# A change to a kernel

A Trainium2 kernel in raw Bass. Each change is traced through the code before it is run; then its result is given, and at the end why.

## The inputs

The reference program's inputs, by name, type and shape:

~~~text
x: float32 [8, 512, 512]
ctx_768: float32 [8, 512, 384]
L0_attn_ln_gamma: float32 [512]
L0_attn_ln_beta: float32 [512]
L0_attn_w_qkv: float32 [512, 3072]
L0_attn_w_out: float32 [1024, 512]
L0_attn_log_temp: float32 [1]
L0_xattn_Wq: float32 [512, 512]
L0_xattn_bq: float32 [512]
L0_xattn_Wk: float32 [384, 512]
L0_xattn_bk: float32 [512]
L0_xattn_Wv: float32 [384, 512]
L0_xattn_bv: float32 [512]
L0_xattn_Wo: float32 [512, 512]
L0_xattn_bo: float32 [512]
L0_ffn_W_fc: float32 [2048, 512]
L0_ffn_b_fc: float32 [2048]
L0_ffn_A_fc: float32 [16, 512]
L0_ffn_B_fc: float32 [2048, 16]
L0_ffn_W_proj: float32 [512, 2048]
L0_ffn_b_proj: float32 [512]
L0_ffn_A_proj: float32 [16, 2048]
L0_ffn_B_proj: float32 [512, 16]
~~~

## The kernel

This version passes the check below. Parts that the changes do not touch are left out, as marked.

~~~python
from contextlib import ExitStack
import numpy as np
import concourse.bass as bass
from concourse import mybir
P = 128
F32, BF16, F16 = mybir.dt.float32, mybir.dt.bfloat16, mybir.dt.float16
I8, I32 = mybir.dt.int8, mybir.dt.int32
ALU = mybir.AluOpType
ACT = mybir.ActivationFunctionType
AX = mybir.AxisListType
ABSMAX = bass.bass_isa.ReduceOp.absmax
NB, T, D = 8, 512, 512
NT, KC = T // P, D // P
H, DH = 16, 64
INNER = H * DH
PAIRS = INNER // P
QKV_UNITS = 2 * PAIRS + 2 * NT
DC, CC = 384, 384 // P
XD = 32
G = P // XD
# ... lines 21 to 25 left out
XSCALE = float(XD) ** -0.5
# ... lines 27 to 30 left out
GROUPS = NB * H // G
# ... lines 32 to 39 left out
class Chain:
    def __init__(self, eng, sem, per, at, base=0):
        self.eng, self.sem, self.per, self.at, self.n, self.base = eng, sem, per, at, 0, base
# ... lines 43 to 45 left out
    def wait(self):
        self.eng.wait_ge(self.sem, self.at * self.per + self.base + self.n)
    def link(self, ins):
        self.step(ins)
        self.wait()
    def end(self):
        assert self.n == self.per, (self.n, self.per)
def decoder(nc, x, ctx_768, g_ln, b_ln, w_qkv, w_out, log_temp, Wq, bq, Wk, bk, Wv, bv, Wo, bo,
# ... lines 54 to 62 left out
    dq_scr = scratch("dq_scr", (NB * H, P, NT, T), I8)
    x1_scr = scratch("x1_scr", (NB, P, NT, D), F32)
    half_scr = [scratch(f"half{n}_scr", (NB * KC, P, T), F16) for n in range(4)]
    v_scr = scratch("v_scr", (NB * KC, P, NT, P), F32)
    oT_scr = scratch("oT_scr", (NB * KC, P, T), F32)
    sums_scr = scratch("sums_scr", (NB * KC, G, T), F32)
    rec_scr = scratch("rec_scr", (NB * KC, G, T), F32)
    x2_scr = scratch("x2_scr", (NB, P, NT, D), F32)
    with ExitStack() as ctx:
        def sb(name, shape, dt):
# ... lines 73 to 79 stand in the diff
            def __init__(self, at=0):
                self.at = at
            def __call__(self, dt, *dims):
                size = {F32: 4, I32: 4, BF16: 2, F16: 2, I8: 1}[dt]
                n = int(np.prod(dims))
                words = (n * size + 3) // 4
                a = arena[:, self.at:self.at + words]
                self.at += words
                assert self.at <= ARENA, self.at
                if dt != F32:
# ... lines 90 to 127 left out
        hi = Carve(ARENA - (24 + 8) * 256)
# ... lines 129 to 133 left out
        dve_step = sem("dve_step")
# ... lines 135 to 137 left out
        def S(name):
            if name not in names:
                names[name] = sem(name)
            return names[name]
# ... lines 142 to 176 left out
        def batches(e, body):
            with e.Fori(0, NB // 2) as j:
                body(j * 2, 0)
                body(j * 2 + 1, 1)
        def batches_peeled(e, body):
            for b in (0, 1):
                body(b, b)
            with e.Fori(1, NB // 2 - 1) as j:
# ... lines 185 to 188 left out
        def through(e, body):
            body(0, 0)
            with e.Fori(0, NB // 2 - 1) as j:
# ... lines 192 to 194 left out
        def is_batch(b, n):
            return isinstance(b, int) and b == n
        def ahead(e, load, store):
            load(0, 0)
            with e.Fori(0, NB // 2 - 1) as j:
# ... lines 200 to 210 left out
        w_parts = Carve(cB.at - KC * 3 * INNER - PAIRS * D)(F32, NB, KC * D)
# ... lines 212 to 221 left out
        assert cB.at <= ARENA - (24 + 8) * 256
# ... lines 223 to 239 left out
        cF = Carve(max(cD.at, cE.at))
# ... lines 241 to 253 left out
        assert cG.at <= ARENA - 8 * 256
        def pair_of_o(n):
            if isinstance(n, int) and n >= NB * PAIRS - PAIRS:
                m = n - (NB * PAIRS - PAIRS)
                return oG_last[:, m, :] if m < PAIRS // 2 else oG[:, n - PAIRS // 2, :]
            return oG[:, n, :] if isinstance(n, int) else oG[:, bass.ds(n, 1), :].rearrange("p a t -> p (a t)")
# ... lines 260 to 265 left out
        cI = Carve(cH.at)
# ... lines 267 to 270 left out
        assert cI.at <= cG.at - KEPT * T
        x1_of = [Carve(at)(F32, NT, D) for at in (NT * INNER // 2, 0, NT * INNER, NT * INNER + NT * D)]
        x1_of[1] = x1_odd
        assert NT * INNER + 2 * NT * D <= cH.at
        cQ = Carve(cG.at - KEPT * T + NB * NT * D)
        x1T = cQ(F32, 2, KC, T)
        q32 = cQ(F32, KC, T)
        q_halves = cQ(F16, 2, 2, KC, T)
        cX = Carve()
# ... lines 280 to 290 stand in the diff
        negX = cX(F32, G, NT)
# ... lines 292 to 298 stand in the diff
        Wf = cJ(F16, KC, F)
        Wp = cJ(F16, FC, D)
        At_f = cJ(F16, KC, P)
        At_p = cJ(F16, FC, P)
        Bt_f = cJ(F16, F)
        Bt_p = cJ(F16, D)
        bp_s = cJ(F32, D)
        x2 = cJ(F32, 2, NT, D)
        at_J = cJ.at
# ... lines 308 to 310 left out
        tS = cJ(F16, 2, T)
        uS = cJ(F16, T)
        gel = cJ(F32, 3, T)
        gh = cJ(F16, 3, T)
        gl = cJ(F16, 3, T)
        cW = Carve(at_J)
        wn = cW(F32, FC * D)
        wnp = wn[:, FC * D // 2:].bitcast(F16)
        wn8 = cW(I8, FC * D)
# ... lines 320 to 326 stand in the diff
        bnat_p = cW(F32, KC, R)
        brep_f = cW(F32, FC, P)
        brep_p = cW(F32, KC, P)
        assert cW.at <= ARENA - 42 * 256
        cK = Carve(ARENA - 42 * 256)
        Wo_s = cK(F32, KC, D)
        bo_s = cK(F32, D)
        oK = cK(F32, 2, KC, T)
        xK = cK(F32, 2, NT, D)
# ... lines 336 to 339 left out
        def _(sp):
# ... lines 341 to 343 left out
            sp.dma_start(ltemp[:, :], log_temp.rearrange("(a b) -> a b", a=1).broadcast_to([P, 1])
                         ).then_inc(const_in, 16)
            def batch_of(a, b):
                return a[b] if isinstance(b, int) else a[bass.ds(b, 1)].rearrange("a s d -> (a s) d")
# ... lines 348 to 359 left out
            sp.dma_start(bv_s, bv.rearrange("(a n) -> a n", a=1).broadcast_to([P, D])).then_inc(S("wI_in"), 16)
# ... lines 361 to 368 left out
            for b in range(NB):
# ... lines 370 to 382 left out
                for o in range(KC):
                    sp.dma_start(v_scr[b * KC + o], vI[:, :, P * o:P * o + P]).then_inc(S("v_stored"), 16)
# ... lines 385 to 403 left out
            def at4(scr, b):
                return scr[b] if isinstance(b, int) else scr[bass.ds(b, 1)].rearrange("a p k t -> p (a k) t")
# ... lines 406 to 410 left out
            def load_hq(b, par):
                sp.wait_ge(S("qkv_mm"), b * DUOS + 1)
                sp.dma_start(hqD[:, par], at4(hq_scr, b)).then_inc(S(f"h_in{par}"), 16)
            def store_qkv(b, par):
                sp.wait_ge(S("qkv_conv"), b * DUOS + 4 + DUOS)
                sp.dma_start(at4(qkv_scr, b), qkvD[:, par]).then_inc(S(f"qkv_stored{par}"), 16)
# ... lines 417 to 420 left out
            def load_pair(b, p):
                sp.wait_ge(S("rs_tile"), (b * H + 2 * p + 2) * NT)
                src = at4(qkv_scr, b)
                sp.dma_start(qE[:, p, :], src[:, p, :]).then_inc(S(f"sc_in{p}"), 16)
                sp.dma_start(kE[:, p, :], src[:, PAIRS + p, :]).then_inc(S(f"sc_in{p}"), 16)
            def store_dq(b, h):
                sp.wait_ge(S("dq_done"), b * (H * NT) + 8 + 4 * h + 4)
                dst = dq_scr[b * H + h] if isinstance(b, int) else dq_scr[bass.ds(b * H + h, 1)].rearrange("a p t j -> p (a t) j")
# ... lines 429 to 431 left out
            with sp.Fori(0, NB - 1) as b:
# ... lines 433 to 441 left out
            def load_dq(b, h):
                sp.wait_ge(S("eG_done"), b * (H * NT) + 4 * h + 4)
                hold(sp)
                src = dq_scr[b * H + h] if isinstance(b, int) else dq_scr[bass.ds(b * H + h, 1)].rearrange("a p t j -> p (a t) j")
                sp.dma_start(dqG[:, h % 4], src).then_inc(S(f"dqG_in{h % 4}"), 16)
            def load_v(b, par):
                sp.wait_ge(S("pvG_mm"), b * H + 1)
                src = at4(qkv_scr, b)[:, 2 * PAIRS:, :]
                sp.dma_start(vG[:, par].rearrange("p t n -> p (t n)"), src.rearrange("p a b -> p (a b)")
# ... lines 451 to 492 left out
            def load_stacks(i, r):
                if not (isinstance(i, int) and i < 4):
                    sp.wait_ge(S("sT_mm"), i * 8 - 24)
                    hold(sp)
                for stack, kind, order in ((Qs, 0, (0, 0, 1, 1)), (Ks, 1, (0, 1, 0, 1))):
                    for q, half in enumerate(order):
                        a = half_scr[2 * kind + half]
                        src = a[i] if isinstance(i, int) else a[bass.ds(i, 1)].rearrange("a p t -> (a p) t")
                        sp.dma_start(stack[XD * q:XD * q + XD, r], src.rearrange("(g d) t -> d g t", g=G)
                                     ).then_inc(S(f"stack_in{r}"), 16)
            def load_v(i, par):
# ... lines 504 to 523 stand in the diff
                sp.dma_start(sums16, spread(sums_scr, i)).then_inc(S("sums16_in"), 16)
            def store_rec(i):
                sp.wait_ge(S("rec_done"), i + 1)
                hold(sp)
                sp.dma_start(spread(rec_scr, i), sums16).then_inc(S("rec_stored"), 16)
            def load_rec(i, par):
                sp.wait_ge(S("rec_stored"), i * 16 + 16)
# ... lines 531 to 537 stand in the diff
            def load_x1(b, par):
                sp.dma_start(xK[:, par], at4(x1_scr, b)).then_inc(S(f"xK_in{par}"), 16)
            def group_dma(i, r):
                known = isinstance(i, int)
                if not (known and i + 4 >= GROUPS):
# ... lines 543 to 558 stand in the diff
            for r in range(P // R):
                sp.dma_start(arep_f[R * r:R * r + R, :], A_fc).then_inc(S("ranks_in"), 16)
                sp.dma_start(arep_p[R * r:R * r + R, :], A_proj).then_inc(S("ranks_in"), 16)
            sp.dma_start(bnat_f, chunk(B_fc)).then_inc(S("ranks_in"), 16)
            sp.dma_start(bnat_p, chunk(B_proj)).then_inc(S("ranks_in"), 16)
            for i in range(4):
                group_dma(i, i)
            with sp.Fori(1, GROUPS // 4 - 1) as j:
                for r in range(4):
                    group_dma(j * 4 + r, r)
            assert cX.at <= X_END
            sp.dma_start(Wo_s, chunk(Wo)).then_inc(S("wI_in"), 16)
            sp.dma_start(bo_s, bo.rearrange("(a n) -> a n", a=1).broadcast_to([P, D])).then_inc(S("wI_in"), 16)
            for b in (0, 1):
                load_values(b, b)
# ... lines 574 to 583 stand in the diff
            def after_batch(b, par):
                sp.wait_ge(S("wo_mm"), b * NT + NT)
                hold(sp)
                load_values(b + 2, par)
                store_x2(b, par)
                sp.wait_ge(S(f"x2_stored{par}"), b * 8 + 32 - 8 * par)
                load_x1(b + 2, par)
            sp.wait_ge(S("wo_mm"), NT)
            with nc.allow_non_contiguous_dma(reason="a column of 2048 numbers"):
                sp.dma_start(bf_s[:, :], col(b_fc)).then_inc(const_in, 16)
            sp.dma_start(bp_s, b_proj.rearrange("(a n) -> a n", a=1).broadcast_to([P, D])).then_inc(const_in, 16)
            with sp.Fori(0, NB // 2 - 1) as j:
                after_batch(j * 2, 0)
                after_batch(j * 2 + 1, 1)
            def load_x2(b, par):
                sp.wait_ge(S(f"out_stored{par}"), b * 8 + 16 - 8 * par)
                sp.dma_start(x2[:, par], at4(x2_scr, b)).then_inc(S(f"x_in{par}"), 16)
            def store_out(b, par):
                sp.wait_ge(S("out_ready"), b + 1)
                dst = out[b] if isinstance(b, int) else out[bass.ds(b, 1)].rearrange("a s d -> (a s) d")
# ... lines 604 to 611 left out
            with sp.Fori(0, NB // 2 - 1) as j:
# ... lines 613 to 621 left out
        def _(pool):
# ... lines 623 to 650 left out
            over_partitions(6, S_WFC, S_WPROJ + 1)
            over_partitions(7, S_ATTN, S_ATTN + 1)
            barrier(pool, 6)
            over_partitions(8, S_O, S_O + 1)
            barrier(pool, 7)
            over_partitions(9, S_Y, S_Y + 1)
            barrier(pool, 8)
            barrier(pool, 9)
            def divide(i, r):
                par = r % 2
# ... lines 661 to 667 stand in the diff
            for i in (GROUPS - 4, GROUPS - 3):
                divide(i, i % 4)
            barrier(pool, 13)
        @block.tensor
        def _(pe):
            mm = nc.tensor.matmul
            pe.wait_ge(const_made, 7)
            def turn_z(b):
                if b:
# ... lines 677 to 694 left out
            def ctx_values(b):
                for t in range(NT):
# ... lines 697 to 699 left out
                    for k in range(CC):
                        last = mm(dst, cxT[:, k, P * t:P * t + P], Wv_s[:, k, :], start=k == 0, stop=k == CC - 1)
                    last.then_inc(S("kv_mm"), 1)
            def ctx_keys(b):
                for o in range(KC):
                    dst = kv_bank(b, CC + NT + o)
                    for k in range(CC):
                        last = mm(dst, Wk_s[:, k, P * o:P * o + P], cxT[:, k, :], start=k == 0, stop=k == CC - 1)
# ... lines 708 to 721 left out
            def qkv_unit(hq, dst, u):
                for k in range(KC):
                    if u < 2 * PAIRS:
                        last = mm(dst, wqkv_q[:, k, P * u:P * u + P], hq[:, k, :],
                                  start=k == 0, stop=k == KC - 1)
                    else:
                        t, n = (u - 2 * PAIRS) // 2, (u - 2 * PAIRS) % 2
                        c0 = 2 * INNER + 512 * n
                        last = mm(dst, hq[:, k, P * t:P * t + P], wqkv_q[:, k, c0:c0 + 512],
# ... lines 731 to 750 left out
            def size_scores(b, par, p, t):
# ... lines 752 to 755 left out
                for n in (0, 1):
                    r = slice(DH * n, DH * n + DH)
                    last = mm(bank[:, 4 + 2 * (t % 2) + n, :], qkvD[r, par, p, P * t:P * t + P],
# ... lines 759 to 768 left out
            with pe.Fori(0, NB // 2 - 1) as j:
# ... lines 770 to 776 left out
            def scores(h, t, dst):
                r = slice(DH * (h % 2), DH * (h % 2) + DH)
                return mm(dst, qE[r, h // 2, P * t:P * t + P], kE[r, h // 2, :], start=True, stop=True)
            with pe.Fori(0, NB) as b:
# ... lines 781 to 796 left out
            def values_of_head(b, par, h):
# ... lines 798 to 802 left out
                for j in range(NT):
                    last = mm(bank[r:r + DH, 4 + (h // 2) % 4, :], vG[:, par, j, DH * (h % H):DH * (h % H) + DH],
# ... lines 805 to 818 left out
            def project(b, par):
                pe.wait_ge(S("ob_ready"), b + 1)
                for t in range(NT):
                    if not (isinstance(b, int) and b < 2):
                        pe.wait_ge(S("y_evac"), b * NT + t + 1 - 2 * NT)
                    for k in range(PAIRS):
                        last = mm(bank[:, 4 * par + t, :], obH[:, par, k, P * t:P * t + P], wout_q[:, k, :],
# ... lines 826 to 839 left out
            def queries(b):
                pe.wait_ge(S("x1T_done"), b * KC + KC)
                for o in range(KC):
                    if b:
                        pe.wait_ge(S("q_evac"), (b - 1) * KC + o + 1)
                    for k in range(KC):
                        last = mm(bank[:, 4 + o, :], Wq_s[:, k, P * o:P * o + P], x1T[:, b % 2, k, :],
# ... lines 847 to 854 left out
            def score_pair(h, r, hs, u, at=0, free=0):
                if not (isinstance(h, int) and h * 2 + u <= free):
                    pe.wait_ge(S("sX_red"), h * 2 + u - free)
                for t in (2 * u, 2 * u + 1):
                    last = mm(bank[:, at + t % 2, :], Qs[:, r, hs, P * t:P * t + P], Ks[:, r, hs, :], start=True, stop=True)
                last.then_inc(S("sX_mm"), 1)
            def key_scores(i, r, c, a):
                if not (isinstance(i, int) and i == 0 and c == 0):
                    pe.wait_ge(S("eX_done"), i * 8 + 2 * c - 1 + a)
                for g in (2 * a, 2 * a + 1):
                    mm(bank[:, 2 + g, :], Ks[:, r, g, P * c:P * c + P], Qs[:, r, g, :], start=True, stop=False)
            def take_max(i, r, c):
# ... lines 867 to 869 left out
                for g in range(G):
                    q = slice(XD * g, XD * g + 3)
                    last = mm(bank[:, 2 + g, :], ones_b[q, :], nmT[q, r % 2, :], start=False, stop=True)
                    if g % 2:
                        last.then_inc(S("sT_mm"), 1)
            def turn_max(i):
                pe.wait_ge(S("nm_ready"), i + 1)
                if not (isinstance(i, int) and i < 2):
                    pe.wait_ge(S("sumS_done"), i - 1)
                hold(pe)
                for t in range(NT):
                    last = nc.tensor.transpose(turned_max[:, P * t:P * t + P], nmp[:, t, :], identb[:, :])
                last.then_inc(S("nmT_mm"), 1)
            def values_of(i, par, k, half):
                c = 2 * (k % 2) + half
                if k < 2:
# ... lines 886 to 899 stand in the diff
            def group(i, r):
                for c in range(NT):
                    scores = not (isinstance(i, int) and i * G + c + LEAD >= NB * H)
                    ahead_h, ahead_r, hs = i * G + c + LEAD, (r + (c + LEAD) // G) % 4, (c + LEAD) % G
                    previous = not (isinstance(i, int) and i == 0)
                    if scores:
                        if hs == 0:
                            pe.wait_ge(S(f"stack_in{ahead_r}"), (i + (c + LEAD) // G) * 32 + 128 - 32 * ahead_r)
                        score_pair(ahead_h, ahead_r, hs, 0)
                    if previous:
                        values_of(i - 1, (r + 1) % 2, c, 0)
                    key_scores(i, r, c, 0)
                    if scores:
                        score_pair(ahead_h, ahead_r, hs, 1)
                    key_scores(i, r, c, 1)
                    if c == NT - 1 and not (isinstance(i, int) and i == GROUPS - 1):
                        turn_max(i + 1)
                    take_max(i, r, c)
                    if previous:
                        values_of(i - 1, (r + 1) % 2, c, 1)
            for h in range(LEAD):
                if h % G == 0:
                    pe.wait_ge(S(f"stack_in{h // G}"), 128)
                for u in (0, 1):
                    score_pair(h, h // G, h % G, u, START_AT[h * 2 + u], 2)
            turn_max(0)
            for i in range(4):
                group(i, i)
            with pe.Fori(1, GROUPS // 4 - 1) as j:
                for r in range(4):
                    group(j * 4 + r, r)
            for i in range(GROUPS - 4, GROUPS):
                group(i, i % 4)
            for k in range(NT):
                for half in (0, 1):
                    values_of(GROUPS - 1, 1, k, half)
            pe.wait_ge(S("wI_in"), 16 * 8)
            pe.wait_ge(S("sX_red"), 2 * NB * H)
            def project_out(b, t):
# ... lines 939 to 943 left out
                for o in range(KC):
                    last = mm(bank[:, u % 5, :], oK[:, b % 2, o, P * t:P * t + P], Wo_s[:, o, :],
# ... lines 946 to 955 left out
            def turn_f32(parts):
                dst = weight_bank()
                for q, src in enumerate(parts):
                    last = nc.tensor.transpose(dst[:, P * q:P * q + P], src, ident[:, :])
                last.then_inc(S("w_turned"), 1)
            def turn_f16(parts):
                dst = weight_bank().bitcast(F16)
                for q, src in enumerate(parts):
                    last = nc.tensor.transpose(dst[:, P * q:P * q + P], src, identh[:, :])
                last.then_inc(S("w_turned"), 1)
            def turn_ranks(n):
                if n == 0:
                    pe.wait_ge(S("ranks_in"), 32 * (P // R + 1))
                if n < 5:
                    src = arep_f if n == 0 else arep_p[:, 512 * (n - 1):512 * n]
                    turn_f32([src[:, P * q:P * q + P] for q in range(KC)])
# ... lines 972 to 993 left out
            for u in range(NB * NT):
                project_out(u // NT, u % NT)
                if u == 4:
                    pe.wait_ge(S("sumS_done"), GROUPS)
                    pe.wait_ge(S("oX_evac"), GROUPS)
# ... lines 999 to 1017 left out
            def ranks(b, par):
                pe.wait_ge(S("xl_done"), b * KC + 2 * KC)
                for k in range(KC):
                    for n, xx in enumerate((xh, xl)):
                        last = mm(bank[:, 7, :], At_f[:, k, :], xx[:, par, k, :], start=k == 0 and n == 0,
                                  stop=k == KC - 1 and n == 1)
                last.then_inc(S("rank_mm"), 1)
            def ffn(b, par):
                pe.wait_ge(S("xl_done"), b * KC + 2 * KC)
                for s in range(FC + 1):
                    if s < FC:
                        pe.wait_ge(S("gel_done"), b * FC + s + 1)
                        dst = bank[:, 4 + s % 2, :]
                        for k in range(KC):
                            for n, xx in enumerate((xh, xl)):
                                mm(dst, Wf[:, k, P * s:P * s + P], xx[:, par, k, :], start=k == 0 and n == 0, stop=False)
                        if s == 0:
                            pe.wait_ge(S("tS_ready"), b + 1)
                        mm(dst, Bt_f[:, P * s:P * s + P], tS[:, par, :], start=False, stop=True).then_inc(S("fc_mm"), 1)
                    if s >= 1:
# ... lines 1038 to 1041 left out
                        for n, gg in enumerate((gh, gl)):
                            for t in range(NT):
                                mm(bank[:, t, :], gg[:, f % 3, P * t:P * t + P], Wp[:, f, :],
                                   start=f == 0 and n == 0, stop=False)
                        mm(bank[:, 6, :], At_p[:, f, :], gh[:, f % 3, :], start=f == 0, stop=False)
                        mm(bank[:, 6, :], At_p[:, f, :], gl[:, f % 3, :], start=False, stop=f == FC - 1
# ... lines 1048 to 1053 left out
                for t in range(NT):
                    mm(bank[:, t, :], uS[:, P * t:P * t + P], Bt_p, start=False, stop=True).then_inc(S("out_mm"), 1)
# ... lines 1056 to 1061 left out
        def _(act):
            A = nc.scalar.activation
# ... lines 1064 to 1068 left out
            def h_out(b):
# ... lines 1070 to 1073 left out
                for k in range(KC):
                    A(hB[:, b % 2, k, :], bank[:, k, :], ACT.Identity, bias=bet[:, k:k + 1], scale=gam[:, k:k + 1]
                      ).then_inc(S("h_ready"), 1)
            def ctx_turned_out(b):
                for n in range(CC):
                    act.wait_ge(S("kv_mm"), b * UNITS_K + n + 1)
                    A(cxT[:, n, :], bank[:, 4 + n % 4, :], ACT.Copy).then_inc(S("kv_evac"), 1)
            def values_kept(b):
                for n in range(CC, CC + NT):
# ... lines 1083 to 1085 left out
                    A(vI[:, n - CC, :], bank[:, 4 + n % 4, :], ACT.Copy).then_inc(S("kv_evac"), 1)
            def keys_kept(b):
                for o in range(KC):
# ... lines 1089 to 1092 left out
                    A(t32[:, o, :], bank[:, 4 + n % 4, :], ACT.Identity, bias=bk16[:, o:o + 1], scale=HALF
# ... lines 1094 to 1105 left out
            def qkv_out(b, par):
                for d in range(DUOS):
                    act.wait_ge(S("qkv_mm"), b * DUOS + DUOS + d + 1)
                    act.wait_ge(S("qkv_conv"), b * DUOS + d + 1)
                    A(q8D[:, 2 * (d % 4):2 * (d % 4) + 2, :], bank[:, 2 * (d % 2):2 * (d % 2) + 2, :], ACT.Identity,
# ... lines 1111 to 1113 left out
            def sums(b, par):
                for h in range(H):
                    act.wait_ge(S("sum_done"), b * H + 4 + h - 1)
                    act.wait_ge(S("negm_ready"), b * H + h + 1)
                    for t in range(NT):
                        c = NT * h + t
                        last = A(e_dump[:, NT * (h % 2) + t, :], dq8[:, h % 4, t, :], ACT.Exp, bias=negm_b[:, par, c:c + 1],
# ... lines 1121 to 1124 left out
            A(log_sum, row_sum[:, :], ACT.Ln).then_inc(S("log_done"), 1)
            act.wait_ge(S("log_done"), 1)
            A(sum_back, log_sum, ACT.Exp, scale=-1.0).then_inc(S("log_done"), 1)
            barrier(act, 6)
            def weigh(b, par):
                for s in range(H):
# ... lines 1131 to 1134 left out
                    for t in range(NT):
                        c = NT * s + t
                        A(eG[:, s % 2, t, :], dqG[:, s % 4, t, :], ACT.Exp, bias=negm_g[:, par, c:c + 1],
# ... lines 1138 to 1140 left out
            for b in range(NB):
                for t in range(NT):
                    act.wait_ge(S("y_mm"), b * NT + t + 1)
                    A(y_of[b][:, t, :], bank[:, 4 * (b % 2) + t, :], ACT.Copy).then_inc(S("y_evac"), 1)
            barrier(act, 8)
            act.wait_ge(S("b16_ready"), 2)
            def x1_turned_out(b):
                for k in range(KC):
# ... lines 1149 to 1151 left out
                    A(x1T[:, b % 2, k, :], bank[:, k, :], ACT.Copy).then_inc(S("x1T_done"), 1)
            def queries_out(b):
                for o in range(KC):
                    act.wait_ge(S("q_mm"), b * KC + o + 1)
                    if b:
                        act.wait_ge(S("split_done"), (NB + b - 1) * KC + o + 1)
                    A(q32[:, o, :], bank[:, 4 + o, :], ACT.Identity, bias=bq16[:, o:o + 1], scale=HALF
                      ).then_inc(S("q_evac"), 1)
            x1_turned_out(0)
            for b in range(NB):
                if b + 1 < NB:
# ... lines 1163 to 1178 stand in the diff
            def group(i, r):
                for c in range(NT):
# ... lines 1181 to 1187 stand in the diff
                        act.wait_ge(S("sT_mm"), i * 8 + 2 * c + a + 1)
                        A(eT[:, r % 2, 2 * a:2 * a + 2, c, :], bank[:, 2 + 2 * a:4 + 2 * a, :], ACT.Exp,
                          scale=XSCALE / HALF ** 2).then_inc(S("eX_done"), 1)
            max_turned(0, 0)
            for i in range(4):
                group(i, i)
            with act.Fori(1, GROUPS // 4 - 1) as j:
                for r in range(4):
                    group(j * 4 + r, r)
# ... lines 1197 to 1203 stand in the diff
                act.dma_start(dst, src).then_inc(S(f"wJ_in{q}"), 16)
            def quantise_weight(n, k):
                for q in range(4):
                    act.wait_ge(S(f"wJ_in{q}"), 16 * n + 16)
                    r = slice(QW * q, QW * q + QW)
                    A(wn8[:, r], wn[:, r], ACT.Identity, scale=inv[:, k:k + 1]).then_inc(S("w8_done"), 1)
            def widen_weight(dst):
                for q in range(4):
                    r = slice(QW * q, QW * q + QW)
                    A(dst[:, r], wn8[:, r], ACT.Copy).then_inc(S("wnh_ready"), 1)
            def moved_by_act(dst, n, f16=False):
                act.wait_ge(S("w_turned"), n + 1)
                src = bank[:, 5 + n % 3, :]
                return A(dst, src.bitcast(F16)[:, 0:512] if f16 else src, ACT.Copy)
            for q in range(KC):
                load_weight(wn[:, QW * q:QW * q + QW].rearrange("p (a d) -> p a d", d=D), chunk(W_fc)[:, KC * q:KC * q + KC, :], q)
            quantise_weight(0, S_WFC)
            for q in range(KC):
# ... lines 1222 to 1228 stand in the diff
            for n in range(5):
                half, full = (Bt_f[:, 512 * n:512 * n + 512], bfull_f[:, 512 * n:512 * n + 512]) if n < 4 else (Bt_p, bfull_p)
                moved_by_act(half, 5 + n)
                moved_by_act(full, 5 + n).then_inc(S("w_moved_act"), 1)
            act.wait_ge(S("w8_done"), 8)
            widen_weight(wnp)
            for n in range(FC):
                moved_by_act(Wf[:, n // 4, 512 * (n % 4):512 * (n % 4) + 512], 10 + n, True).then_inc(S("w_moved_act"), 1)
            for n in range(FC):
                moved_by_act(Wp[:, n, :], 26 + n, True).then_inc(S("w_moved_act"), 1)
            def x2_turned_out(b, k):
# ... lines 1240 to 1243 left out
                A(x2T[:, k, :], bank[:, 7, :], ACT.Copy, scale=HALF).then_inc(S("x2T_done"), 1)
            def hidden(b, par):
                for f in range(FC):
# ... lines 1247 to 1249 left out
                    A(gel[:, f % 3, :], bank[:, 4 + f % 2, :], ACT.Gelu, bias=bf_s[:, f:f + 1],
# ... lines 1251 to 1254 left out
            for k in range(KC):
                act.wait_ge(S("x2_turned"), k + 1)
                A(x2T[:, k, :], bank[:, 5 + (42 + k) % 3, :], ACT.Copy, scale=HALF).then_inc(S("x2T_done"), 1)
# ... lines 1258 to 1260 left out
        def _(dve):
            V = nc.vector
            one = [0]
            def link(ins):
                one[0] += 1
                ins.then_inc(dve_step, 1)
                dve.wait_ge(dve_step, one[0])
            def amax(dst, src, ax=AX.X):
                return V.tensor_reduce(dst, src, ax, ALU.max, apply_absolute_value=True)
            def power_of_two(lo, hi_, src=None):
# ... lines 1271 to 1313 left out
            def norm_moments(ch, src):
                for t in range(NT):
                    ch.step(V.bn_stats(bn6[:, t, :], src[:, t, :]))
# ... lines 1317 to 1331 left out
            def norm_stats(ch, src):
                norm_moments(ch, src)
                norm_factors(ch)
            def normed(dst, src, t):
                return V.tensor_scalar(dst, src, mv[:, t, 0:1], rstd[:, t:t + 1], ALU.subtract, ALU.mult)
# ... lines 1337 to 1418 left out
            def size_qkv(b, par):
                for u in range(QH):
                    dve.wait_ge(S("qkv_sized"), b * QH + u + 1)
                    s = 2 * (u % 4)
                    amax(stats[:, bass.ds(b * QH + u, 1)], bank[:, s:s + 2, :], AX.XY).then_inc(S("qkv_red"), 1)
                    if u == 2:
                        dve.wait_ge(S("part_in"), b * 16 + 16)
                        part = w_parts[:, b, :] if isinstance(b, int) else w_parts[:, bass.ds(b, 1), :].rearrange("p a n -> p (a n)")
                        amax(w_peak[:, bass.ds(b, 1)], part).then_inc(S("part_sized"), 1)
# ... lines 1428 to 1437 left out
            with dve.Fori(0, NB) as b:
                for p in range(PAIRS):
                    for t in range(NT):
                        n = 4 + 2 * (t % 2)
                        dve.wait_ge(S("sc_mm"), b * (PAIRS * NT) + p * NT + t + 1)
                        amax(stats[:, bass.ds(b * (PAIRS * NT) + p * NT + t, 1)], bank[:, n:n + 2, :], AX.XY
# ... lines 1444 to 1452 left out
            link(V.reciprocal(fac[:, C_OFF:C_OFF + 1], fac[:, C_DOTS:C_DOTS + 1]))
# ... lines 1454 to 1456 left out
            def keep_rows(b, par):
                dve.wait_ge(S("sum_done"), b * H + 4 + H)
                dve.wait_ge(S("negm_ready"), b * H + H)
                V.tensor_copy(neg_m[:, bass.ds(b * (H * NT), H * NT)], negm_b[:, par, :])
                V.tensor_copy(row_sum[:, bass.ds(b * (H * NT), H * NT)], sum_b[:, par, :]).then_inc(S("rows_kept"), 1)
# ... lines 1462 to 1490 left out
            link(V.reciprocal(inv[:, both], scale[:, both]))
# ... lines 1492 to 1494 left out
            link(V.reciprocal(row_q[:, :], row_sum[:, :]))
# ... lines 1496 to 1503 left out
            def row_factors(b, par):
                V.tensor_copy(negm_g[:, par, :], neg_m[:, bass.ds(b * (H * NT), H * NT)]).then_inc(S("row_cols"), 1)
# ... lines 1506 to 1514 left out
            def pair_peak(b, p):
                dve.wait_ge(S("oG_evac"), b * PAIRS + 4 + p + 1)
                amax(stats[:, bass.ds(b * PAIRS + p, 1)], pair_of_o(b * PAIRS + p)).then_inc(S("oG_peak"), 1)
# ... lines 1518 to 1551 left out
            def quantise_o(b, par):
                if not is_batch(b, 0):
                    dve.wait_ge(S("ob_ready"), b)
                flat = lambda a: a.rearrange("p a t -> p (a t)")
                if is_batch(b, NB - 1):
                    n = PAIRS // 2 * T
                    V.tensor_scalar(o8H[:, 0:n], flat(oG_last), fac[:, C_O:C_O + 1], FLOOR, ALU.mult, ALU.add)
                    last = V.tensor_scalar(o8H[:, n:2 * n], flat(oG[:, KEPT - PAIRS // 2:KEPT, :]), fac[:, C_O:C_O + 1], FLOOR,
                                           ALU.mult, ALU.add)
                else:
                    src = oG[:, b * PAIRS:b * PAIRS + PAIRS, :] if isinstance(b, int) else oG[:, bass.ds(b * PAIRS, PAIRS), :]
                    last = V.tensor_scalar(o8H, flat(src), fac[:, C_O:C_O + 1], FLOOR, ALU.mult, ALU.add)
# ... lines 1564 to 1596 left out
                for o in range(KC):
                    dve.wait_ge(S("q_evac"), b * KC + o + 1)
                    ch.link(V.tensor_copy(q_halves[:, b % 2, 0, o, :], q32[:, o, :]))
                    V.tensor_tensor(q_halves[:, b % 2, 1, o, :], q32[:, o, :], q_halves[:, b % 2, 0, o, :], ALU.subtract
                                    ).then_inc(S("split_done"), 1)
                ch.end()
            for b in (0, 1):
                residual_norm(b)
            for b in range(NB):
                if b + 2 < NB:
# ... lines 1607 to 1613 stand in the diff
            def max_pair(h, mp, hs, u, at=0):
                dve.wait_ge(S("sX_mm"), h * 2 + u + 1)
                V.tensor_reduce(mxX[:, mp, hs, 2 * u:2 * u + 2], bank[:, at:at + 2, :], AX.X, ALU.max).then_inc(S("sX_red"), 1)
            def split_max(i, mp, first, second):
                ch = Chain(dve, S("nm_step"), 5, i)
                by_tile = lambda a: a.rearrange("p g t -> p t g")
                if first:
                    dve.wait_ge(S("sX_red"), i * 8 + 8)
                    if not (isinstance(i, int) and i == 0):
                        dve.wait_ge(S("nmT_mm"), i)
# ... lines 1624 to 1633 left out
            def clip(i, r, c, a):
                heads = slice(0, G) if a is None else slice(2 * a, 2 * a + 2)
                n = 2 if a is None else 1
                dve.wait_ge(S("eX_done"), i * 8 + 2 * c + (a or 0) + n)
                e = eT[:, r, heads, c, :]
# ... lines 1639 to 1645 left out
            def invert(i):
                dve.wait_ge(S("sums16_in"), i * 16 + 16)
                V.reciprocal(sums16, sums16).then_inc(S("rec_done"), 1)
            def group(i, r):
                first, last = (isinstance(i, int) and i == k for k in (0, GROUPS - 1))
                for c in range(NT):
                    for u in (0, 1):
                        if not (isinstance(i, int) and i * G + c + LEAD >= NB * H):
                            max_pair(i * G + c + LEAD, (r + (c + LEAD) // G) % 2, (c + LEAD) % G, u)
                        if c == 0 and not first:
                            clip(i - 1, 1 - r, NT - 1, u)
                        if c == 1:
                            clip(i, r, 0, u)
                        if (c, u) == (2, 0):
                            clip(i, r, 1, None)
                        if (c, u) == (2, 1) and not last:
                            split_max(i + 1, 1 - r, True, False)
                        if (c, u) == (3, 0) and not last:
                            split_max(i + 1, 1 - r, False, True)
                        if last and (c, u) == (1, 0):
# ... lines 1666 to 1681 stand in the diff
                group(i, i % 2)
            for a in (0, 1):
# ... lines 1684 to 1693 stand in the diff
                ch = Chain(dve, S("norm_step"), NT + NORM, b, NB * (NORM + 2 + NORM))
                dve.wait_ge(S(f"xK_in{par}"), 16 * (b // 2) + 16)
                for t in range(NT):
                    ch.step(V.tensor_tensor(xK[:, par, t, :], xK[:, par, t, :], bo_s, ALU.add))
                ch.wait()
                for t in range(NT):
                    u = b * NT + t
                    dve.wait_ge(S("wo_mm"), u + 1)
                    V.tensor_tensor(xK[:, par, t, :], bank[:, u % 5, :], xK[:, par, t, :], ALU.add
# ... lines 1703 to 1717 left out
            def halves_of_a(n):
                dve.wait_ge(S("w_turned"), n + 1)
                src = bank[:, 5 + n % 3, :]
                dst = (At_f if n == 0 else At_p[:, 4 * (n - 1):4 * n, :]).rearrange("p a b -> p (a b)")
                low = lambda a: a.rearrange("p (a h b) -> p a h b", h=2, b=R)[:, :, 1, :]
                link(V.tensor_scalar(dst, src, HALF, None, ALU.mult))
                V.scalar_tensor_tensor(low(dst), low(src), HALF, low(dst), ALU.mult, ALU.subtract).then_inc(S("w_moved_dve"), 1)
# ... lines 1725 to 1817 left out
~~~

## The check

Each version is built for the chip and then run in the instruction-level simulator with its race detector on. The run must end, and the outputs must be finite and agree with the reference within bounds. A version can fail by a data race, a semaphore race, a deadlock, NaN or inf, wrong values, a read of memory that it has not written, or a refusal by the build. The simulator fills memory that was never written with NaN and refuses most reads of bytes that still belong to an earlier tile.

## Change 1, to the kernel above

~~~diff
--- before.py
+++ after.py
@@ -73,7 +73,7 @@
             return ctx.enter_context(nc.sbuf_tensor(name, shape, dt))
         def sem(name):
             return ctx.enter_context(nc.semaphore(name))
-        ARENA = 190 * 1024 // 4
+        ARENA = 197 * 1024 // 4
         arena = sb("arena", [P, ARENA], F32)
         bank = ctx.enter_context(nc.psum_tensor("bank", [P, 8, 512], F32))
         class Carve:
@@ -280,11 +280,11 @@
         X_END = ARENA - 42 * 256
         Qs = cX(F16, 4, G, T)
         Ks = cX(F16, 4, G, T)
-        vX = cX(F32, 2, NT, P)
+        vX = cX(F32, 2, NT * G, 2 * XD)
         eT = cX(F32, 2, G, NT, T)
-        oX = cX(F32, 4, T)
-        sumS = cX(F32, 2, T)
-        recB = cX(F32, 2, T)
+        oX = cX(F32, 4, 2, T)
+        recB = cX(F32, 2, 2, T)
+        sum_tail = eT[:, 0, 1, 0:2, :]
         sums16 = cX(F32, G * T // P)
         mxX = cX(F32, 2, G, NT)
         capX = cX(F32, G, NT)
@@ -292,7 +292,6 @@
         restX = cX(F32, G, NT)
         nmp = cX(BF16, NT, P)
         nmT = cX(BF16, 2, T)
-        ones = cX(F32, XD)
         ones_b = cX(BF16, P)
         turned_max = bank[:, 7, :].bitcast(BF16)[:, 0:T]
         cJ = Carve()
@@ -320,7 +319,7 @@
         wnh = cW(F16, FC * D)
         bfull_f = cW(F32, F)
         bfull_p = cW(F32, D)
-        assert cX.at <= cW.at
+        cW.at = max(cW.at, cX.at)
         arep_f = cW(F32, D)
         arep_p = cW(F32, F)
         bnat_f = cW(F32, FC, R)
@@ -504,20 +503,25 @@
                 if not (isinstance(i, int) and i < 2):
                     sp.wait_ge(S("pvX_mm"), i - 1)
                     hold(sp)
-                sp.dma_start(vX[:, par], at4(v_scr, i)).then_inc(S(f"vX_in{par}"), 16)
+                src = v_scr[i].rearrange("p t n -> p (t n)") if isinstance(i, int) else v_scr[bass.ds(i, 1)].rearrange("a p t n -> p (a t n)")
+                sp.dma_start(vX[:, par, :, 0:XD], src.rearrange("p (q x) -> p q x", x=XD)).then_inc(S(f"vX_in{par}"), 16)
             def store_group(i, r):
                 sp.wait_ge(S("oX_ready"), i + 1)
                 hold(sp)
                 dst = oT_scr[i] if isinstance(i, int) else oT_scr[bass.ds(i, 1)].rearrange("a p t -> (a p) t")
-                sp.dma_start(dst, oX[:, r]).then_inc(S(f"oX_stored{r % 2}"), 16)
+                for g in range(G):
+                    q = 2 * XD * (g % 2)
+                    sp.dma_start(dst[XD * g:XD * g + XD, :], oX[q:q + XD, r, g // 2, :]).then_inc(S(f"oX_stored{r % 2}"), 16)
             def group_of(scr, i):
                 return scr[i] if isinstance(i, int) else scr[bass.ds(i, 1)].rearrange("a g t -> (a g) t")
             def spread(scr, i):
                 return group_of(scr, i).rearrange("g (x n) -> (g x) n", n=G * T // P)
-            def store_sums(i, par):
+            def store_sums(i, r):
                 sp.wait_ge(S("sumS_done"), i + 1)
+                sp.wait_ge(S("oX_evac"), i + 1)
                 hold(sp)
-                sp.dma_start(group_of(sums_scr, i), sumS[0:P:XD, par, :]).then_inc(S(f"sums_stored{par}"), 16)
+                dst = group_of(sums_scr, i).rearrange("(n a) t -> a n t", a=2)
+                sp.dma_start(dst, oX[XD:P:2 * XD, r, :, :]).then_inc(S(f"sums_stored{r % 2}"), 16)
             def load_spread(i, par):
                 sp.wait_ge(S(f"sums_stored{par}"), i * 8 + 16 - 8 * par)
                 hold(sp)
@@ -531,7 +535,8 @@
                 hold(sp)
                 for g in range(G):
                     row = rec_scr[i, g:g + 1, :] if isinstance(i, int) else rec_scr[bass.ds(i, 1), g, :]
-                    sp.dma_start(recB[XD * g:XD * g + XD, par, :], row.broadcast_to([XD, T])).then_inc(S(f"rec_in{par}"), 16)
+                    q = 2 * XD * (g % 2)
+                    sp.dma_start(recB[q:q + XD, par, g // 2, :], row.broadcast_to([XD, T])).then_inc(S(f"rec_in{par}"), 16)
             def load_values(b, par):
                 src = oT_scr[b * KC:b * KC + KC] if isinstance(b, int) else oT_scr[bass.ds(b * KC, KC)]
                 sp.dma_start(oK[:, par], src.rearrange("o p t -> p o t")).then_inc(S(f"oK_in{par}"), 16)
@@ -543,16 +548,16 @@
                     load_stacks(i + 4, r)
                 if not (known and i + 1 >= GROUPS):
                     load_v(i + 1, (r + 1) % 2)
+                if not (known and i < 3):
+                    store_rec(i - 3)
+                if not (known and i < 4):
+                    store_group(i - 4, r)
                 if not (known and i < 2):
-                    store_rec(i - 2)
+                    store_sums(i - 2, (r + 2) % 4)
                 if not (known and i < 3):
-                    store_group(i - 3, (r + 1) % 4)
-                if not (known and i < 1) and not (known and i == GROUPS - 1):
-                    store_sums(i - 1, (r + 1) % 2)
+                    load_rec(i - 3, (r + 1) % 2)
                 if not (known and i < 2):
-                    load_rec(i - 2, r % 2)
-                if not (known and i < 1) and not (known and i == GROUPS - 1):
-                    load_spread(i - 1, (r + 1) % 2)
+                    load_spread(i - 2, r % 2)
             for i in range(4):
                 load_stacks(i, i)
             load_v(0, 0)
@@ -574,10 +579,12 @@
                 load_x1(b, b)
             for i in range(GROUPS - 4, GROUPS):
                 group_dma(i, i % 4)
-            for i in (GROUPS - 3, GROUPS - 2, GROUPS - 1):
+            store_rec(GROUPS - 3)
+            load_rec(GROUPS - 3, (GROUPS - 3) % 2)
+            for i in range(GROUPS - 4, GROUPS):
                 store_group(i, i % 4)
             for par in (0, 1):
-                sp.wait_ge(S(f"oX_stored{par}"), 8 * GROUPS)
+                sp.wait_ge(S(f"oX_stored{par}"), 4 * 8 * GROUPS)
             def store_x2(b, par):
                 sp.wait_ge(S("x2_ready"), b + 1)
                 sp.dma_start(at4(x2_scr, b), xK[:, par]).then_inc(S(f"x2_stored{par}"), 16)
@@ -661,7 +668,8 @@
                 pool.wait_ge(S(f"rec_in{par}"), (i * 8 + 16 - 8 * par) * G)
                 pool.wait_ge(S("oX_evac"), i + 1)
                 hold(pool)
-                nc.gpsimd.tensor_tensor(oX[:, r, :], oX[:, r, :], recB[:, par, :], ALU.mult).then_inc(S("oX_ready"), 1)
+                flat = lambda a: a.rearrange("p n t -> p (n t)")
+                nc.gpsimd.tensor_tensor(flat(oX[:, r]), flat(oX[:, r]), flat(recB[:, par]), ALU.mult).then_inc(S("oX_ready"), 1)
             with pool.Fori(0, GROUPS // 4 - 1) as j:
                 for r in range(4):
                     divide(j * 4 + r, r)
@@ -886,14 +894,13 @@
                     pe.wait_ge(S("clipped"), i * 8 + 2 * c + 2)
                 if k == 0 and half == 0:
                     pe.wait_ge(S("nmT_ready"), i + 1 if isinstance(i, int) and i == GROUPS - 1 else i + 2)
-                if k == 2 and half == 0:
                     pe.wait_ge(S(f"vX_in{par}"), i * 8 + 16 - 8 * par)
-                    if not (isinstance(i, int) and i == 0):
-                        pe.wait_ge(S("oX_evac"), i)
+                if k == 2 and half == 0 and not (isinstance(i, int) and i == 0):
+                    pe.wait_ge(S("oX_evac"), i)
                 hold(pe)
-                for g in range(G):
-                    w = ones if k < 2 else vX[:, par, c, XD * g:XD * g + XD]
-                    last = mm(bank[XD * g:XD * g + XD, 7 if k < 2 else 6, :], w, eT[:, par, g, c, :],
+                for g in ((2, 3) if k < 2 else (0, 1)):
+                    q = 2 * XD * (g % 2)
+                    last = mm(bank[q:q + 2 * XD, 7 if k < 2 else 6, :], vX[:, par, c * G + g, :], eT[:, par, g, c, :],
                               start=c == 0, stop=c == NT - 1)
                 if c == NT - 1:
                     last.then_inc(S("sumX_mm" if k == 1 else "pvX_mm"), 1)
@@ -1163,16 +1170,17 @@
                     x1_turned_out(b + 1)
                 queries_out(b)
             barrier(act, 9)
-            def sums_out(i, par):
+            def free_place(i, r):
+                if not (isinstance(i, int) and i < 4):
+                    act.wait_ge(S(f"oX_stored{r % 2}"), ((i - 2) * 8 - 8 * (r % 2)) * G)
+            def sums_out(i, r):
                 act.wait_ge(S("sumX_mm"), i + 1)
-                if not (isinstance(i, int) and i < 2):
-                    act.wait_ge(S(f"sums_stored{par}"), i * 8 - 8 * par)
-                A(sumS[:, par], bank[:, 7, :], ACT.Copy).then_inc(S("sumS_done"), 1)
+                free_place(i, r)
+                A(oX[:, r, 1, :], bank[:, 7, :], ACT.Copy).then_inc(S("sumS_done"), 1)
             def values_out(i, r):
                 act.wait_ge(S("pvX_mm"), i + 1)
-                if not (isinstance(i, int) and i < 4):
-                    act.wait_ge(S(f"oX_stored{r % 2}"), (i - 2) * 8 - 8 * (r % 2))
-                A(oX[:, r, :], bank[:, 6, :], ACT.Copy).then_inc(S("oX_evac"), 1)
+                free_place(i, r)
+                A(oX[:, r, 0, :], bank[:, 6, :], ACT.Copy).then_inc(S("oX_evac"), 1)
             def max_turned(i, par):
                 act.wait_ge(S("nmT_mm"), i + 1)
                 A(nmT[:, par, :], turned_max, ACT.Copy).then_inc(S("nmT_ready"), 1)
@@ -1181,7 +1189,7 @@
                     if c == 0 and not (isinstance(i, int) and i < 2):
                         values_out(i - 2, (r + 2) % 4)
                     if c == 2 and not (isinstance(i, int) and i == 0):
-                        sums_out(i - 1, (r + 1) % 2)
+                        sums_out(i - 1, (r + 3) % 4)
                     if c == NT - 1 and not (isinstance(i, int) and i == GROUPS - 1):
                         max_turned(i + 1, (r + 1) % 2)
                     for a in (0, 1):
@@ -1197,7 +1205,7 @@
             for i in range(GROUPS - 4, GROUPS):
                 group(i, i % 4)
             values_out(GROUPS - 2, 2)
-            sums_out(GROUPS - 1, 1)
+            sums_out(GROUPS - 1, 3)
             values_out(GROUPS - 1, 3)
             QW = FC * D // 4
             def load_weight(dst, src, q):
@@ -1222,7 +1230,7 @@
                 act.wait_ge(S("w8_done"), q + 1)
                 load_weight(wn[:, QW * q:QW * q + QW], chunk(W_proj)[:, q, :], q)
             for par in (0, 1):
-                act.wait_ge(S(f"oX_stored{par}"), 8 * GROUPS)
+                act.wait_ge(S(f"oX_stored{par}"), 4 * 8 * GROUPS)
             widen_weight(wnh)
             act.wait_ge(S("wnh_ready"), 4)
             quantise_weight(1, S_WPROJ)
@@ -1607,7 +1615,8 @@
                     residual_norm(b + 2)
                 split_queries(b)
             barrier(dve, 9)
-            link(V.memset(ones, 1.0))
+            link(V.memset(vX.rearrange("p a q x -> p (a q) x")[:, :, XD:2 * XD], 1.0))
+            link(V.memset(recB.rearrange("p a n t -> p (a n t)"), 0.0))
             link(V.memset(ones_b, 1.0))
             link(V.memset(nmp.rearrange("p a b -> p (a b)"), 0.0))
             slots = nmp.rearrange("p t (g x) -> p t g x", g=G)
@@ -1666,16 +1675,18 @@
                             spread_ranks()
                         if (c, u) == (3, 1):
                             clip(i, r, 2, None)
-                        if (c, u) == (3, 1) and not (isinstance(i, int) and i < 2):
+                        if (c, u) == (3, 1) and not (isinstance(i, int) and i < 3):
+                            invert(i - 3)
+                        if (c, u) == (3, 1) and last:
                             invert(i - 2)
             for h in range(LEAD):
                 if h == G:
                     split_max(0, 0, True, True)
                 for u in (0, 1):
                     max_pair(h, h // G, h % G, u, START_AT[h * 2 + u])
-            group(0, 0)
-            group(1, 1)
-            with dve.Fori(1, GROUPS // 2 - 1) as j:
+            for i in range(4):
+                group(i, i % 2)
+            with dve.Fori(2, GROUPS // 2 - 1) as j:
                 for r in range(2):
                     group(j * 2 + r, r)
             for i in (GROUPS - 2, GROUPS - 1):
@@ -1684,10 +1695,14 @@
                 clip(GROUPS - 1, 1, NT - 1, a)
             for i in (GROUPS - 2, GROUPS - 1):
                 dve.wait_ge(S("sumS_done"), i + 1)
-                link(V.reciprocal(sumS[:, i % 2, :], sumS[:, i % 2, :]))
                 dve.wait_ge(S("oX_evac"), i + 1)
+                dve.wait_ge(S("pvX_mm"), GROUPS)
+                for q in (0, 2 * XD):
+                    link(V.tensor_copy(sum_tail[q:q + XD], oX[q + XD:q + 2 * XD, i % 4]))
+                link(V.reciprocal(sum_tail[0:3 * XD], sum_tail[0:3 * XD]))
                 dve.wait_ge(S("oX_ready"), i)
-                V.tensor_tensor(oX[:, i % 4, :], oX[:, i % 4, :], sumS[:, i % 2, :], ALU.mult).then_inc(S("oX_ready"), 1)
+                V.tensor_tensor(oX[0:3 * XD, i % 4], oX[0:3 * XD, i % 4], sum_tail[0:3 * XD], ALU.mult
+                                ).then_inc(S("oX_ready"), 1)
             dve.wait_ge(S("wI_in"), 16 * 8)
             def add_projected(b):
                 par = b % 2
~~~

### Trace

1. Hunks in order.
- ARENA goes from 190 KiB to 197 KiB.
- vX gains ones columns. oX becomes [4,2,T] and recB [2,2,T]. sumS is removed. sum_tail = eT[:,0,1,0:2,:]. ones is removed.
- The assert becomes `cW.at = max(cW.at, cX.at)`.
- load_v writes columns 0:XD. store_group issues four DMAs. store_sums reads oX partitions 32 and 96. load_rec has a new layout.
- group_dma runs store_rec, store_group, store_sums and the loads one group later; the SP tail and its totals follow.
- The Pool divide is flattened.
- values_of puts heads 2,3 in bank 7 and heads 0,1 in bank 6, with M=64.
- ACT gets free_place, and sums_out writes oX[:,r,1].
- DVE memsets vX's ones and recB, runs invert one group later and peels four groups. Its tail uses sum_tail.

2. Space. In words: Qs+Ks 8192, vX 2048 (to 10240), eT 16384 (to 26624), oX 4096 (to 30720), recB 2048 (to 32768). The small tiles (16+32+16·3+256+512+64 = 928) bring cX to 33696. X_END = 155·256 = 39680, so that fits. `at_J` is 15360. wn 8192, wn8 2048, wnh 4096, bfull 2560 reach 32256, so the max is 33696. The ranks add 512+2048+2048+512 = 5120 and 20·R, giving 38816+20R. R is left out; up to 43 fits. The other SBUF tensors are left out too, so the chip total cannot be formed.

3. Do the heads land correctly? g maps to q=64·(g%2), slot g//2. With k<2, g=2,3 go to bank 7 and then oX[:,r,1]; otherwise g=0,1 go to bank 6 and oX[:,r,0]. Sums sit at q+32. store_sums takes partitions 32 and 96 as a, with row = 2n+a = g. load_v's q index is t·4+g and PE reads `c * G + g`. All agree. Output starts 0 and 64 are column tiles. Chunks 0..3 arrive over (k,half), with start at c=0 and stop at c=3.

4. Is anything unwritten? vX ones and recB's untouched rows get memsets, linked, before PE's clipped wait and before SP's rec_done wait. Ones and values occupy disjoint columns. recB zeros multiply sum rows of oX only after store_sums, since divide needs rec_in, back through rec_stored, sums16_in and sums_stored.

5. Bank 7. turn_max(i+1) waits `sumS_done` ≥ i, so sums_out(i-1) has read the bank. values_of's k=0 waits nmT_ready i+2, after the turned max is copied. Bank 6's first write is behind `oX_evac`.

6. SP order, middle trip i=8. load_stacks(12) waits sT_mm ≥ 72, so PE group 8's reads of the stacks are over. store_rec(5) needs invert(5), issued in DVE group 8. Its input load_spread(5) was in trip 7. store_group(4) needs load_rec(4), also trip 7. store_sums(6) needs values_out(6), ACT group 8 c=0. load_rec(5) overwrites recB of group 3, freed since store_group(4) waited oX_ready ≥ 5. load_spread(6) follows load_rec(5), which waited for store_rec(5) to finish reading sums16. First trips: i=2 stores sums 0, i=3 stores rec 0, i=4 stores group 0. No cycle is visible: ACT group i at c=2 needs store_group(i-5), in trip i-1, which asks nothing of ACT later than group i's start.

7. Last trip. group_dma(31) does store_rec(28), store_group(27), store_sums(29), load_rec(28), load_spread(29). DVE group 31 runs invert(28) then invert(29). SP then stores rec 29 and loads it, and Pool divides 28 and 29. This closes without a cycle.

8. free_place counts. Group 4: (2·8)·4 = 64, store_group(0)'s four DMAs. Group 5: (24-8)·4 = 64. Totals 4·8·32 = 1024 = 16·64. In steady trips store_group(I-2) is issued after ACT has passed the wait for I-4. In the tail, sums_out(31) waits oX_stored1 ≥ 896 for group 27, while store_group(29) may already be in flight on that semaphore. SP waits on `oX_stored1` only after it has issued 29, and the Trainium skill's DMA page says one HWDGE queue does not complete in FIFO order. This is a possible mixed count, narrow in time: it stays as a secondary suspicion.

9. Does sum_tail collide with other tiles? It lies at 12288..13312, in eT's parity 0. Its last PE reader is values_of(30), covered by `pvX_mm` ≥ 32. wn starts at 15360, so ACT's weight loads miss it. x2 covers it, but is loaded much later. wnh and bfull over oX and recB wait for oX_stored ≥ 1024.

10. Tail values. For i=30, two linked copies fill partitions 0:32 and 64:96. The reciprocal covers 0:96, where rows 32:64 hold old clipped exponentials. Those products land only in oX's sum rows, which no later store reads. Input starts match at 0, so the two-input multiply is legal.

11. Can the i=31 copies overwrite sum_tail too early? Before the change each i had its own `sumS[:, i % 2, :]`; now both trips share one buffer. Trip 30 ends with `V.tensor_tensor(oX..., oX..., sum_tail[0:3 * XD], ALU.mult).then_inc(S("oX_ready"), 1)`, not linked. Trip 31 waits sumS_done 32, oX_evac 32 and pvX_mm 32, all from ACT and PE and independent of that multiply. Then `V.tensor_copy(sum_tail[q:q + XD], ...)` writes what the multiply reads. The wait that would cover it, `dve.wait_ge(S("oX_ready"), i)` with i=31, comes after the copies and the reciprocal. dve_step does not count the multiply.

12. Does engine order close it? The Trainium skill's VectorE page says that a Vector instruction not held starts before the previous one has finished, and that the drain is not a visibility fence; it gives no explicit promise for a write after a read. The kernel waits in the like place on ACT: `widen_weight(wnh)` reads wn8, then `act.wait_ge(S("wnh_ready"), 4)`, ACT's own count, stands before `quantise_weight(1, S_WPROJ)` rewrites wn8. That wait protects nothing else printed. So a same-engine overwrite after a read is treated as needing a semaphore, and the new tail has none.

13. Ranking. Layout, sums, counts and order hold. The sum_tail reuse is present on every schedule: read by the multiply of group 30, overwritten by the copy of group 31, with no wait between. The oX_stored1 mix is only possible. The forecast is a data race on sum_tail; the remaining doubt is whether in-order issue on the Vector engine is accepted as ordering the pair.

Verdict before the run: it fails with a data race (chance of passing: 36 in 100).

### Result

The version failed with a data race.

~~~text
RaceCondition: Single-core race (core 0)
WRITE(arena) without proper synchronization with prior op READ(arena) which is DVE instruction #3361, but this WRITE is only synchronized with DVE instructions through #3360.
Prior Instruction I-18691 : DVE TensorTensor wait:S[oX_ready]>=30 out=[dt.float32@arena_set+28672:[[50432, 96], [1, 1024]]] in=[dt.float32@arena_set+28672:[[50432, 96], [1, 1024]], dt.float32@arena_set+12288:[[50432, 96], [1, 1024]]] op=AluOpType.mult  update:S[oX_ready]++1
Current Instruction I-18695 : DVE TensorCopy wait:S[pvX_mm]>=32 out=[dt.float32@arena_set+12288:[[50432, 32], [1, 1024]]] in=[dt.float32@arena_set+1643520:[[50432, 32], [1, 1024]]]  update:S[dve_step]++1
~~~

## Trying a fix

Steps 11 and 12 found it. The READ is I-18691, the group 30 multiply on sum_tail at 12288; the WRITE is I-18695, the group 31 tensor_copy. DVE instruction #3361 is covered only through #3360. The existing oX_ready wait for 31 counts that multiply, so it must precede the copies.

~~~diff
--- before.py
+++ after.py
@@ -1698,8 +1698,8 @@
                 dve.wait_ge(S("oX_evac"), i + 1)
                 dve.wait_ge(S("pvX_mm"), GROUPS)
+                dve.wait_ge(S("oX_ready"), i)
                 for q in (0, 2 * XD):
                     link(V.tensor_copy(sum_tail[q:q + XD], oX[q + XD:q + 2 * XD, i % 4]))
                 link(V.reciprocal(sum_tail[0:3 * XD], sum_tail[0:3 * XD]))
-                dve.wait_ge(S("oX_ready"), i)
                 V.tensor_tensor(oX[0:3 * XD, i % 4], oX[0:3 * XD, i % 4], sum_tail[0:3 * XD], ALU.mult
                                 ).then_inc(S("oX_ready"), 1)
~~~

Pool supplies 30 counts of oX_ready and the group 30 multiply the 31st, so group 31's copies now follow it. Group 30 waits only for Pool, whose last divide needs invert(29), already issued before the tail, so no cycle arises. No count or space total changes. The remaining risk is a fault hidden behind this one, chiefly the `oX_stored1` increments suspected in step 8, though the passing kernel had the like overlap. Chance of passing: 78 in 100.

The patched version passed the check.

The run confirms that an `oX_ready` wait ahead of the copies orders this pair for the checker; the patched version was not run on a chip. The patch cures that fault and keeps the shared `sum_tail`. Group 30 gets more order than it needs: its copies and reciprocal can no longer overlap Pool's divide 29. The pass does not prove the `oX_stored1` order of step 8 for a chip. There `store_group(29)` could first wait for the 896 counts.

## Why change 1 failed

The deciding rule comes from the message: issue order on DVE does not count as synchronization for a write after a read. Before the change a separate buffer per trip, `sumS[:, i % 2, :]`, protected these lines.

The Trainium skill's VectorE page differs for this pair. In its held model, the copy's input starts in quadrant 1 while the last SBUF read started in quadrant 0, so the copy starts only when every earlier Vector instruction has finished. By that model, which the page says no vendor document describes, a chip would not be harmed and only the checker objects; the moved wait would then add no order that this pair lacks on a chip.

The trace in hindsight. The trace's forecast was right, and step 11 decided it.

Step 12 is incomplete in saying the VectorE page "gives no explicit promise for a write after a read". Its held rule covers this copy: input quadrant 1 against 0. The checker's rule was there inferred from an ACT wait, a guess the message now confirms for DVE.

The result settles step 13's doubt whether in-order issue suffices: not for the checker. Step 8's count of 896 recounts, 14 odd groups of 64. The patched version keeps those lines; its simulator pass does not settle that doubt for a chip.

To carry over. When per-trip buffers are merged into one, check that a wait covering the previous trip's last reader stands before the new trip's first write, even on one engine. A right wait placed after that write does not help.
